# A change to a kernel

A Trainium2 kernel in raw Bass. Each change is traced through the code before it is run; then its result is given, and at the end why.

## The inputs

From the reference program:

~~~python
kernel_name = 'mk_adaln_d1_jaxref_r4_08ee38'
~~~

The reference program's inputs, by name, type and shape:

~~~text
L0_attn_x: float32 [4, 1024, 256]
L0_attn_wq: float32 [256, 256]
L0_attn_bq: float32 [256]
L0_attn_wk: float32 [256, 256]
L0_attn_bk: float32 [256]
L0_attn_wv: float32 [256, 256]
L0_attn_bv: float32 [256]
L0_attn_wg: float32 [256, 256]
L0_attn_bg: float32 [256]
L0_attn_wo: float32 [256, 256]
L0_attn_bo: float32 [256]
L0_attn_wd: float32 [16, 256]
L0_attn_bd: float32 [16]
L0_attn_gamma: float32 [256]
L0_attn_beta: float32 [256]
L0_ffn_norm_weight: float32 [256]
L0_ffn_router_w: float32 [8, 256]
L0_ffn_sw1: float32 [256, 1024]
L0_ffn_sb1: float32 [1024]
L0_ffn_sw2: float32 [1024, 256]
L0_ffn_sb2: float32 [256]
L0_ffn_ew1: float32 [8, 256, 1024]
L0_ffn_eb1: float32 [8, 1024]
L0_ffn_ew2: float32 [8, 1024, 256]
L0_ffn_eb2: float32 [8, 256]
L0_c: float32 [4, 256]
L0_wmod: float32 [256, 1536]
~~~

## The kernel

This version passes the check below. Parts that the changes do not touch are left out, as marked.

~~~python
from contextlib import ExitStack
import numpy as np
import concourse.bass as bass
from concourse import mybir
F32 = mybir.dt.float32
BF16 = mybir.dt.bfloat16
I32 = mybir.dt.int32
U32 = mybir.dt.uint32
ALU = mybir.AluOpType
ACT = mybir.ActivationFunctionType
AX = mybir.AxisListType
P = 128
B, T, E = 4, 1024, 256
H = 16
HD = E // H
NT = B * T // P
TB = T // P
KC = E // P
NE = 8
HID = 1024
HC = HID // P
GH = 4
HG = H // GH
NG = B * HG
QH = T // 512
LN2 = float(np.log(2.0))
# ... lines 27 to 31 left out
N_EXT = 9
ROWS_FAR = ROWS_NEAR + N_EXT
STEPS = 2 * QH * TB
BLOCKS = STEPS // 2
NMAX = GH * TB * 2
# ... lines 37 to 39 left out
OPEN = 1
SLOTS = 2 * B * T + NE * P
NTILE = SLOTS // P
def constants():
    f = np.float32
    k = np.arange(T)
    inv = (1.0 / 10000.0 ** (np.arange(0, HD, 2, dtype=f) / f(HD))).astype(f)
    ang = np.arange(T, dtype=f)[:, None] * inv[None, :]
    ang = np.concatenate([ang, ang], axis=-1).astype(f)
    d = np.arange(P) % HD
    cos = np.cos(ang)[:, d].T.astype(f)
    sin = (np.sin(ang)[:, d] * np.where(d % 2 == 0, -1.0, 1.0)[None, :]).T.astype(f)
    ident = np.eye(P, dtype=f)
    relu = np.maximum(np.arange(P)[:, None] - np.arange(P)[None, :], 0).astype(f)
    before = (np.arange(P)[:, None] < np.arange(P)[None, :]).astype(f)
    same_head = (np.arange(P)[:, None] // HD == np.arange(P)[None, :] // HD).astype(f) / f(HD)
# ... lines 56 to 62 stand in the diff
    place = np.broadcast_to((np.arange(2 * NT) + 1).astype(f), (P, 2 * NT)).copy()
# ... lines 64 to 70 stand in the diff
    def __init__(self, eng, sem, alone=None):
        self.eng, self.sem, self.n, self.base, self.alone = eng, sem, 0, 0, alone
    def start(self, base):
        self.base, self.n = base, 0
# ... lines 75 to 78 left out
    def apart(self, ins):
        self.n += 1
        ins.then_inc(self.sem, 1)
        self.eng.wait_ge(self.sem, self.alone(self.eng, self.base + self.n))
def build(nc, a, out, dbg=None, upto=99):
    ctx = ExitStack()
    with ctx:
        def sb(name, shape, dt=F32):
            return ctx.enter_context(nc.sbuf_tensor(name, shape, dt))
        def sem(name):
            return ctx.enter_context(nc.semaphore(name))
# ... lines 90 to 100 stand in the diff
        yS = dram("yS", [2 * B * T + SLOTS, E])
        bank = [ctx.enter_context(nc.psum_tensor(f"bank{i}", [P, 512], F32)) for i in range(4, 8)]
        score_ps = [ctx.enter_context(nc.psum_tensor(f"score{i}", [P, 2, 512], F32)) for i in range(2)]
        low = [score_ps[0][:, 0, :], score_ps[0][:, 1, :], score_ps[1][:, 0, :], score_ps[1][:, 1, :]]
        hib = [t[:, :] for t in bank]
        max_ps = hib[0:2]
        out_ps = hib[2:4]
# ... lines 108 to 116 left out
        smallT = sb("smallT", [P, 56 + NE * HC])
# ... lines 118 to 125 left out
        LDb = sb("LDb", [P, B * H])
        def region(e, k, n, dt=F32):
            ap = W[:, :, :, :].rearrange("p e w x -> p (e w x)")[:, e * 4096 + k:e * 4096 + k + n]
            return ap if dt == F32 else ap.bitcast(dt)
        stackQ = [region(4 + i, 0, 2048, BF16).rearrange("p (h t) -> p h t", h=GH) for i in range(4)]
        stackK = [region(4 + i, 2048, 2048, BF16).rearrange("p (h t) -> p h t", h=GH) for i in range(4)]
# ... lines 132 to 145 left out
        csT = sb("csT", [P, 2, T])
# ... lines 147 to 152 left out
        NTr = region(6, 0, 2048).rearrange("p (c t) -> p c t", c=KC)
        sw1 = region(6, 2048, 2048).rearrange("p (c h) -> p c h", c=KC)
        HT = region(7, 0, 4096).rearrange("p (c t) -> p c t", c=HC)
        GT2 = OT
# ... lines 157 to 163 stand in the diff
        st3 = sb("st3", [P, 4, 6])
        mvf = sb("mvf", [P, KC, 2])
        gst = sb("gst", [P, KC, 2])
        q3 = sb("q3", [P, 8, KC])
        stx = sb("stx", [P, TB, 6])
        mvx = sb("mvx", [P, TB, 2])
        q8 = sb("q8", [P, 8, TB])
        LG = sb("LG", [P, NT, NE])
# ... lines 172 to 191 stand in the diff
        Dec = [region(2, 2048 + 512 * i, 512).rearrange("p (h t) -> p h t", h=GH) for i in range(2)]
        Os = [region(3, 512 * i, 512) for i in range(2)]
        mp = sb("mp", [P, NMAX])
        mc = sb("mc", [P, NMAX // 2])
# ... lines 196 to 210 left out
        eidx = region(5, 0, 256).rearrange("p (t e) -> p t e", e=NE)
        before = region(5, 256, P)
        tile_no = region(5, 384, NTILE)
        lane = region(5, 1680, P)
        place = region(5, 1808, 2 * NT).rearrange("p (k t) -> p k t", k=2)
        part = region(5, 1872, 1)
        spare = region(4, 3640, NTILE)
        TC = 8
        one_a = [region(5, 2048 + 512 * i, 512, BF16).rearrange("p (j x) -> p j x", j=TC) for i in range(4)]
        one_b = [x.bitcast(BF16).rearrange("p (j v x) -> p j v x", j=TC, v=2) for x in
                 (region(5, 512, 576), region(5, 1088, 576), misc[:, :, :].rearrange("p k e -> p (k e)")[:, 0:576],
# ... lines 222 to 237 left out
        Xg = [misc[:, i, :] for i in range(2)]
        XT = [misc[:, 2 + i, :].rearrange("p (c t) -> p c t", c=KC) for i in range(2)]
# ... lines 240 to 242 left out
        s_cst = sem("constants_loaded")
# ... lines 244 to 247 left out
        s_wtr = sem("weights_transposed")
        s_wev = sem("weights_copied")
# ... lines 250 to 253 left out
        s_dve = sem("dve_chain")
# ... lines 255 to 259 left out
        s_proj = sem("projection_made")
        s_qkev = sem("qk_copied")
        s_vev = sem("v_copied")
# ... lines 263 to 274 left out
        s_zb = sem("decay_z")
        s_e16 = sem("decay_exp")
        s_pd = sem("decay_pd")
        s_ld = sem("log_decay")
        s_qe = sem("decay_rows")
        s_qeo = sem("decay_rows_stored")
        s_ldo = sem("log_decay_stored")
        s_ldb = sem("log_decay_loaded")
        s_kx = sem("key_rows_loaded")
        s_stk = [sem(f"stack_loaded{i}") for i in range(4)]
# ... lines 285 to 350 left out
        s_out = sem("x_stored")
        s_c5 = sem("dve_chain5")
        s_c4 = sem("rows_chain")
# ... lines 354 to 360 stand in the diff
                if eng not in count_reg:
                    count_reg[eng] = eng.alloc_register(f"count{len(count_reg)}")
                eng.reg_add(count_reg[eng], count, 0)
                count = count_reg[eng]
            eng.wait_ge(s_ones, 1)
            return count
# ... lines 367 to 369 left out
        def _(sp):
            for opened in (s_ldo, s_pout, s_gout, s_vout, s_qeo, s_od[0], s_od[1], s_mrow):
                sp.nop().then_inc(opened, OPEN)
            def first(dst, src):
                sp.dma_start(dst, src).then_inc(s_w, 16)
            def cst(dst, src):
                sp.dma_start(dst, src, allow_slow_non_contiguous=True).then_inc(s_cst, 16)
# ... lines 377 to 380 left out
            first(wdn[0:H, :], a["L0_attn_wd"])
            first(rwn[0:NE, :], a["L0_ffn_router_w"])
            first(ebn[0:NE * HC, :], a["L0_ffn_eb1"].rearrange("e (c p) -> (e c) p", p=P))
            for i, w in enumerate(("wq", "wk", "wv", "wg", "wo")):
# ... lines 385 to 388 left out
            for i, w in enumerate(("bq", "bk", "bg", "gamma", "beta")):
                col = (0, 2, 4, 8, 10)[i]
                cst(fcol[:, col:col + KC], a["L0_attn_" + w].rearrange("(c p) -> p c", p=P))
            cst(cosT, a["c_cos"])
# ... lines 393 to 398 stand in the diff
            cst(head_avg[:, :], a["c_head"])
            cst(sb1c[:, :], a["L0_ffn_sb1"].rearrange("(c p) -> p c", p=P))
            load_x(2)
            load_x(3)
            with sp.Fori(0, B) as b:
                for c in range(4):
                    w, oc = c // 2, c % 2
                    sp.wait_ge(s_p3, OPEN + 4 * b + c + 1)
                    sp.dma_start(qkS[bass.ds(b, 1), w, :, P * oc:P * oc + P, :].rearrange("o k p t -> p (o k) t"),
                                 pb[:, c, :, :]).then_inc(s_pout, 16)
                sp.wait_ge(s_gate, OPEN + 4 * b + 4)
                for oc in range(KC):
                    sp.dma_start(gS[bass.ds(b, 1), P * oc:P * oc + P, :].rearrange("o p t -> p (o t)"),
                                 gz[:, 2 * oc:2 * oc + 2, :].rearrange("p n t -> p (n t)")).then_inc(s_gout, 16)
                sp.wait_ge(s_vev, OPEN + 4 * b + 4)
# ... lines 414 to 426 stand in the diff
            sp.wait_ge(s_qeo, OPEN + 48 * B)
            for i in range(4):
                for h in range(GH):
                    sp.dma_start(stackK[i][ROW_M:ROWS_FAR, h, :], a["c_kext"].bitcast(BF16)).then_inc(s_kx, 16)
            def load_stack(b, hg):
                for j in range(6):
                    for w, part, st in ((0, Q_PART[j], stackQ[hg]), (1, K_PART[j], stackK[hg])):
# ... lines 434 to 440 stand in the diff
                sp.wait_ge(s_mx, MSEQ * (g + 1) + 2)
                st = stackQ[place_max.hg]
                sp.dma_start(st[ROW_M:ROW_M + 1, :, :].rearrange("o h (q t) -> o (h q) t", t=P), mrow[:, :]).then_inc(s_mrow, 16)
            def store_out(b, hg, qh):
                g = base_of(b) + hg
                sp.wait_ge(s_oev, 2 * g + qh + 3)
                for i in range(GH):
                    f0 = (GH * hg + i) * HD
                    sp.dma_start(sS[bass.ds(b, 1), GH * hg + i, 512 * qh:512 * qh + 512],
                                 Os[qh][32 * i + HD:32 * i + HD + 1, :]).then_inc(s_od[qh], 16)
                    sp.dma_start(oS[bass.ds(b, 1), f0:f0 + HD, 512 * qh:512 * qh + 512].rearrange("o p t -> p (o t)"),
# ... lines 452 to 480 left out
            def load3(b):
                sp.dma_start(OT, oS[bass.ds(b, 1), :, :].rearrange("o (c p) t -> p (o c) t", p=P)).then_inc(s_ot, 16)
                for h in range(H):
                    sp.dma_start(RB[HD * (h % 8):HD * (h % 8) + HD, h // 8, :],
                                 rS[bass.ds(b, 1), h, :].broadcast_to([HD, T])).then_inc(s_rb, 16)
                sp.dma_start(GT, gS[bass.ds(b, 1), :, :].rearrange("o (c p) t -> p (o c) t", p=P)).then_inc(s_ot, 16)
            def guarded(b, last):
                for hg in range(HG):
# ... lines 489 to 494 left out
                    if last and hg == 3:
# ... lines 496 to 500 left out
                        sp.dma_start(sb2_row, a["L0_ffn_sb2"].unsqueeze(0).broadcast_to([P, E])).then_inc(s_sw, 16)
                        sp.dma_start(nw_row, a["L0_ffn_norm_weight"].unsqueeze(0).broadcast_to([P, E])).then_inc(s_sw, 16)
# ... lines 503 to 506 left out
            def body3(b, last):
# ... lines 508 to 511 left out
                sp.dma_start(nS[bass.ds(b * T, T), :].rearrange("(t p) e -> p t e", p=P), H2).then_inc(s_nst, 16)
# ... lines 513 to 525 left out
            sp.dma_start(region(5, 0, 256), a["c_eidx"]).then_inc(s_rc, 16)
            sp.dma_start(before, a["c_before"]).then_inc(s_rc, 16)
            sp.dma_start(tile_no, a["c_tile"]).then_inc(s_rc, 16)
            sp.dma_start(lane, a["c_lane"]).then_inc(s_rc, 16)
            sp.dma_start(place.rearrange("p k t -> p (k t)"), a["c_place"]).then_inc(s_rc, 16)
            sp.dma_start(part, a["c_part"]).then_inc(s_rc, 16)
            sp.dma_start(spare, a["c_spare"]).then_inc(s_rc, 16)
# ... lines 533 to 536 left out
            sp.dma_start(eb2r.rearrange("p e o -> p (e o)"),
                         a["L0_ffn_eb2"].rearrange("e o -> (e o)").unsqueeze(0).broadcast_to([P, NE * E])).then_inc(s_eb2, 16)
# ... lines 539 to 547 left out
            def load_results(b):
                for k in range(2):
                    sp.dma_start(Yb[b % 2][k], yS[(k * B + b) * T:(k * B + b) * T + T, :].rearrange("(t p) e -> p t e", p=P)).then_inc(s_yl[b % 2], 16)
# ... lines 551 to 559 left out
        def _(pool):
            g = nc.gpsimd
            for opened in (s_cosm, s_dec, s_qe):
                pool.nop().then_inc(opened, OPEN)
# ... lines 564 to 570 stand in the diff
                    pool.wait_ge(s_qkev, 8 * b + 2 * c + 2)
                    if c:
                        pool.wait_ge(s_rr, OPEN + 4 * b + c)
                    g.tensor_tensor(rope_1[:, c % 2, :], qs[:, c, :], cosT, ALU.mult).then_inc(s_cosm, 1)
                    if c:
                        pool.wait_ge(s_p1, 4 * b + c)
                        g.tensor_tensor(rope_r[:, (c - 1) % 2, :], rope_r[:, (c - 1) % 2, :], pb[:, c - 1, 0, :], ALU.subtract).then_inc(s_r1, 1)
                pool.wait_ge(s_p1, 4 * b + 4)
                g.tensor_tensor(rope_r[:, 1, :], rope_r[:, 1, :], pb[:, 3, 0, :], ALU.subtract).then_inc(s_r1, 1)
                pool.wait_ge(s_ld, b + 1)
                pool.wait_ge(s_qeo, apart(pool, OPEN + 48 * b))
                chain.apart(g.tensor_scalar(qc, qrow, lt[:, 9:10], None, ALU.mult))
                chain(g.tensor_copy(qeb[:, 3, :], qc))
# ... lines 584 to 591 stand in the diff
                done = 0
                for s in range(STEPS):
                    qh, kt, hp = s // 16, s % 16 // 2, s % 2
                    if kt // 4 == qh:
                        if s == 0:
                            pool.wait_ge(s_dect, GH * (gr + 1))
# ... lines 598 to 604 left out
            def pool3(b):
                chain.start(POOL3 + 2 * b)
                bb = bass.ds(b, 1)
                if not isinstance(b, int):
                    pool.wait_ge(s_g2e, apart(pool, OPEN + 4 * b - 4))
                chain.apart(g.tensor_tensor(gabo, rows[:, 0, bb, :].rearrange("p o e -> p (o e)"), bo_row[:, :], ALU.mult))
                xb = X[:, bass.ds(b * TB, TB), :]
                g.tensor_tensor(xb, xb, gabo.unsqueeze(1).broadcast_to([P, TB, E]), ALU.add).then_inc(s_xbo, 1)
                pool.wait_ge(s_h2, b + 1)
                chain.apart(g.tensor_tensor(gbsb, rows[:, 3, bb, :].rearrange("p o e -> p (o e)"), sb2_row, ALU.mult))
                g.tensor_tensor(xb, xb, gbsb.unsqueeze(1).broadcast_to([P, TB, E]), ALU.add).then_inc(s_xsb, 1)
            POOL3 = B * POOL_CH
# ... lines 617 to 621 left out
            def stage_indices(dst, src, tile, count):
                g.tensor_copy(dst[:, :], src[:, bass.ds(tile, 4)]).then_inc(s_gi, 1)
                pool.wait_ge(s_gi, apart(pool, count) if not isinstance(count, int) else count)
# ... lines 625 to 642 left out
            def pool5(it, last):
# ... lines 644 to 649 left out
                for u in range(4):
                    if not last:
                        if u >= 2:
                            pool.wait_ge(s_xtr, apart(pool, OPEN + 4 * it + 3 + u))
                        gather(u)
                    pool.wait_ge(s_y, apart(pool, 4 * it + u + 1))
# ... lines 656 to 662 left out
        def _(act):
# ... lines 664 to 666 left out
            act.wait_ge(s_wev, 6)
            s.activation(cE, smallT[:, 48:56].rearrange("p (c b) -> p c b", c=KC), ACT.Exp, scale=-1.0).then_inc(s_ce, 1)
            for n in range(8):
                b, half = n // 2, n % 2
                act.wait_ge(s_mod, n + 2)
                s.copy(rows[:, 2 * half:2 * half + 2, b, :], low[n % 4].rearrange("p (k e) -> p k e", k=2)).then_inc(s_rowc, 1)
            act.wait_ge(s_cst, 16 * N_CST)
            with act.Fori(0, B) as b:
                for half in range(2):
                    for fc in range(KC):
                        n = 2 * half + fc
                        act.wait_ge(s_tr, apart(act, OPEN + 4 * b + n + 1))
                        if n == 0:
                            act.wait_ge(s_proj, OPEN + 17 * b)
                            act.wait_ge(s_mean, apart(act, OPEN + b))
                            act.wait_ge(s_modc, 1)
                        s.activation(hT[:, fc, 512 * half:512 * half + 512], low[n][:, :], ACT.Identity,
                                     bias=modT[:, fc, bass.ds(b, 1)], scale=modT[:, 2 + fc, bass.ds(b, 1)],
                                     accum_out=hsum[:, 2 * fc + half:2 * fc + half + 1]).then_inc(s_hT, 1)
                def part1(c):
# ... lines 687 to 689 left out
                    s.copy(pb[:, c, 0, :], rope_r[:, c % 2, :]).then_inc(s_p1, 1)
                def part2(c):
                    act.wait_ge(s_r1, 4 * b + c + 1)
                    s.copy(pb[:, c, 1, :], rope_r[:, c % 2, :]).then_inc(s_p2, 1)
# ... lines 694 to 700 stand in the diff
                    s.activation(qs[:, c, 512 * half:512 * half + 512], hib[j % 4], ACT.Identity,
# ... lines 702 to 712 stand in the diff
                    s.activation(gz[:, j - 8, :], hib[j % 4], ACT.Silu, bias=fcol[:, 4 + oc:5 + oc]).then_inc(s_gate, 1)
                part2(1)
                part1(2)
# ... lines 716 to 725 stand in the diff
            act.wait_ge(s_vout, OPEN + 16 * B)
            act.wait_ge(s_proj, OPEN + 17 * B)
            def out_copy(gr, qh):
                act.wait_ge(s_pv, BLOCKS * gr + 8 * qh + 8 + 4)
                act.wait_ge(s_od[qh], OPEN + 128 * gr)
                s.copy(Os[qh], out_ps[qh]).then_inc(s_oev, 1)
            def act_slot(b, hg):
                gr = base_of(b) + hg
                for i in range(GH):
                    hcol = b * H + (GH * hg + i)
                    s.activation(Dec[hg % 2][:, i, :], relu_t[:, :], ACT.Exp, scale=LDb[:, bass.ds(hcol, 1)]).then_inc(s_dect, 1)
                for st in range(STEPS):
                    act.wait_ge(s_s, STEPS * gr + st + 1)
                    act.wait_ge(s_pv, BLOCKS * gr + st // 2 + 1)
                    s.activation(Pb[st % PRING], score_ps[st % 2][:, :, :], ACT.Exp).then_inc(s_exp, 1)
# ... lines 741 to 745 left out
            with act.Fori(0, B) as b:
                for hg in range(HG):
                    if hg < 2:
                        act.wait_ge(s_dec, apart(act, OPEN + 16 * base_of(b)))
                    else:
                        act.wait_ge(s_dec, apart(act, OPEN + 16 * (base_of(b) + hg - 1)))
                    act_slot(b, hg)
            def act_shared(b):
                for half in range(2):
                    for hc in range(HC):
# ... lines 756 to 759 left out
                        s.activation(HT[:, hc, :], hib[n % 2], ACT.Relu, bias=sb1c[:, hc:hc + 1]).then_inc(s_relu, 1)
            def act3b(b):
                for n in range(4):
                    act.wait_ge(s_ntr, 4 * b + n + 1)
                    half, fc = n // 2, n % 2
                    s.copy(NTr[:, fc, 512 * half:512 * half + 512], low[n]).then_inc(s_nT, 1)
# ... lines 766 to 771 left out
            s.activation(PR.rearrange("p t e -> p (t e)"), LG[:, :, :].rearrange("p t e -> p (t e)"), ACT.Exp, scale=-1.0).then_inc(s_ex4, 1)
            act_shared(B - 1)
            def x_copy(i, it, u):
# ... lines 775 to 777 left out
                s.copy(XT[u % 2].rearrange("p c t -> p (c t)"), hib[2 + u % 2][:, 0:KC * P]).then_inc(s_xT, 1)
            def relu(i, u, e):
                act.wait_ge(s_htr, apart(act, i + 1))
                if not (isinstance(i, int) and i < 2):
                    act.wait_ge(s_d, apart(act, i - 1))
                for hc in range(HC):
                    s.activation(Ht[u % 2][:, hc, :], low[2 + hc // 4][:, P * (hc % 4):P * (hc % 4) + P], ACT.Relu,
                                 bias=smallT[:, bass.ds(e * HC + 56 + hc, 1)]).then_inc(s_hr, 1)
            def act5(it, first, last):
                for u in range(4):
                    i = 4 * it + u
                    e = act.value_load(ET[0:1, bass.ds(i, 1)], min_val=0, max_val=NE - 1)
# ... lines 790 to 799 left out
            with act.Fori(0, B // 2) as ib:
                for j in range(2):
                    act.wait_ge(s_yl[j], apart(act, 32 * ib + 32))
                    for t in range(TB):
                        ins = s.activation(Yb[j][0][:, t, :], Yb[j][0][:, t, :], ACT.Identity, scale=WG[:, 0, bass.ds(2 * TB * ib + TB * j + t, 1)])
                    ins.then_inc(s_w0, 1)
        @block.vector
        def _(dve):
            v = nc.vector
            for opened in (s_p3, s_vev, s_rr, s_g2e, s_mean, s_zb, s_g2m, s_mc):
                dve.nop().then_inc(opened, OPEN)
            chain = Chain(dve, s_dve)
            for i in range(5):
                dve.wait_ge(s_wtr, i + 1)
# ... lines 814 to 819 stand in the diff
            chain(v.tensor_tensor(scT, smallT[:, 48:56].rearrange("p (c b) -> p c b", c=KC), cE, ALU.mult))
            dve.wait_ge(s_ones, 1)
            for c in range(KC):
# ... lines 823 to 832 left out
            def statistics(b):
# ... lines 834 to 837 left out
                chain(ins)
                for t in range(TB * b, TB * b + TB):
                    ins = v.bn_aggr(mv1[:, t, :], st6[:, t, :])
                chain(ins)
                chain(v.tensor_scalar(tmpA[:, tiles], mv1[:, tiles, 1], 1e-5, None, ALU.add))
                rsqrt(chain, rst1[:, tiles], tmpB[:, tiles], tmpA[:, tiles])
            statistics(0)
            dve.wait_ge(s_mod, 1)
            v.tensor_copy(modT[:, 0:2, :], hib[2][:, 0:8].rearrange("p (n b) -> p n b", n=2)).then_inc(s_dve, 1)
            chain.n += 1
            v.tensor_scalar(modT[:, 2:4, :], hib[2][:, 8:16].rearrange("p (n b) -> p n b", n=2), 1.0, None, ALU.add).then_inc(s_modc, 1)
            statistics(1)
            dve.wait_ge(s_cst, 16 * N_CST)
            chain(v.tensor_scalar(fcol[:, 0:2], fcol[:, 0:2], 0.25, None, ALU.mult))
            chain(v.memset(Vx[:, :, :, HD:32], 1.0))
            base1 = chain.n
            def normalise(b):
                for t in range(TB):
# ... lines 856 to 858 left out
                    v.tensor_scalar(xh[:, t, :], X[:, bass.ds(tt, 1), :].rearrange("p o e -> p (o e)"),
                                    mv1[:, bass.ds(tt, 1), 0], rst1[:, bass.ds(tt, 1)],
                                    ALU.subtract, ALU.mult).then_inc(s_xh, 1)
            def batch(b, base, last):
                chain.start(base)
                dve.wait_ge(s_hT, OPEN + 4 * b + 4)
                chain(v.tensor_tensor(mean2[:, :], hsum[:, 0:4:2], hsum[:, 1:4:2], ALU.add))
                v.tensor_scalar(mean2[:, :], mean2[:, :], 1.0 / T, None, ALU.mult).then_inc(s_mean, 1)
# ... lines 867 to 872 stand in the diff
                    chain(v.tensor_tensor(rope_s[:, c % 2, :], rope_s[:, c % 2, :], sinT, ALU.mult))
                    dve.wait_ge(s_cosm, OPEN + 4 * b + c + 1)
                    if c >= 2:
                        rest2(c - 2)
                        dve.wait_ge(s_p3, OPEN + 4 * b + c - 1)
                    else:
                        dve.wait_ge(s_p3, OPEN + 4 * b)
# ... lines 880 to 912 stand in the diff
            normalise(0)
            base1 = chain.n
            batch(0, base1, False)
            assert chain.n == per1
            statistics(2)
            statistics(3)
            base2 = chain.base + chain.n - per1
# ... lines 920 to 948 left out
            def invert(b0, b1, count):
                dve.wait_ge(s_sums, count)
                v.reciprocal(sums[:, b0:b1, :], sums[:, b0:b1, :]).then_inc(s_inv, 1)
            ch3 = Chain(dve, s_c3, apart)
            def front_a(b):
# ... lines 954 to 959 left out
                ch3.apart(ins)
# ... lines 961 to 966 left out
            def front_b(b):
# ... lines 968 to 970 left out
                v.tensor_copy(gst[:, :, :].rearrange("p c k -> p (c k)"), hib[0][:, 0:4]).then_inc(s_gst, 1)
                dve.wait_ge(s_gst, b + 1)
                ch3(v.tensor_tensor(q3[:, 0, :], gst[:, :, 0], gst[:, :, 0], ALU.mult))
                ch3(v.tensor_tensor(q3[:, 1, :], gst[:, :, 1], q3[:, 0, :], ALU.subtract))
# ... lines 975 to 978 left out
                ch3(v.tensor_tensor(q3[:, 4, :], fcol[:, 10:12], q3[:, 4, :], ALU.subtract))
# ... lines 980 to 985 left out
            def tail(b):
# ... lines 987 to 989 left out
                for n in range(4):
                    dve.wait_ge(s_wo, 4 * b + n + 1)
                    u = U[:, n % 2, :].rearrange("p (t e) -> p t e", t=2)
                    v.tensor_tensor(u, low[n][:, :].rearrange("p (t e) -> p t e", t=2),
                                    rows[:, 0, bass.ds(b, 1), :].broadcast_to([P, 2, E]), ALU.mult).then_inc(s_woev, 1)
                    dve.wait_ge(s_woev, 4 * b + n + 1)
                    xx = X[:, bass.ds(b * TB + 2 * n, 2), :]
# ... lines 997 to 999 left out
                ch3.apart(ins)
                for t in range(TB):
                    ins = v.bn_stats(stx[:, t, :], X[:, bass.ds(b * TB + t, 1), :].rearrange("p o e -> p (o e)"))
                ch3.apart(ins)
# ... lines 1004 to 1010 left out
                cb, sbr = (rows[:, k, bass.ds(b, 1), :].rearrange("p o e -> p (o e)") for k in (2, 1))
                for t in range(TB):
                    ins = v.scalar_tensor_tensor(H2[:, t, :], X[:, bass.ds(b * TB + t, 1), :].rearrange("p o e -> p (o e)"),
                                                 mvx[:, t, 0:1], cb, ALU.subtract, ALU.mult)
# ... lines 1015 to 1018 left out
                ch3.apart(ins)
                for t in range(TB):
                    ins = v.bn_stats(stx[:, t, :], H2[:, t, :])
                ch3.apart(ins)
# ... lines 1023 to 1034 left out
            def dve_shared(b, n0, n1):
                dve.wait_ge(s_xsb, b + 1)
                for n in range(n0, n1):
                    dve.wait_ge(s_g2, OPEN + 4 * b + n + 1)
                    u = U[:, n % 2, :].rearrange("p (t e) -> p t e", t=2)
                    v.tensor_tensor(u, hib[2 + n % 2].rearrange("p (t e) -> p t e", t=2),
                                    rows[:, 3, bass.ds(b, 1), :].broadcast_to([P, 2, E]), ALU.mult).then_inc(s_g2m, 1)
# ... lines 1042 to 1044 left out
            def dve3b(b):
                dve.wait_ge(s_lg, b + 1)
                v.tensor_copy(LG[:, bass.ds(b * TB, TB), :].rearrange("p t e -> p (t e)"), hib[3][:, 0:TB * NE]).then_inc(s_lgc, 1)
# ... lines 1048 to 1098 left out
            c5(v.reciprocal(sm, sm))
# ... lines 1100 to 1103 left out
            c5(v.tensor_copy(TOT.rearrange(flat), low[1][:, 0:NT * NE]))
# ... lines 1105 to 1107 left out
            c5(v.tensor_tensor(EXC, CUM.rearrange("p e t -> p t e"), TOT, ALU.subtract))
# ... lines 1109 to 1111 left out
            c5(v.tensor_tensor(tslot, tinc, ntf, ALU.subtract))
            c5(v.tensor_scalar(tslot, tslot, float(P), None, ALU.mult))
            c5(v.tensor_tensor(EXC, EXC, tslot.unsqueeze(1).broadcast_to([P, NT, NE]), ALU.add))
            c5(v.tensor_tensor(POS.rearrange(flat), low[0][:, 0:NT * NE], EXC.rearrange(flat), ALU.add))
# ... lines 1116 to 1127 left out
            def slot_marks(c):
# ... lines 1129 to 1132 left out
                c5(v.tensor_tensor(one_a[c % 4], lane.unsqueeze(1).broadcast_to([P, TC, P]),
                                   RF[:, k, t0:t0 + TC].unsqueeze(2).broadcast_to([P, TC, P]), ALU.is_equal))
                c5(v.tensor_tensor(ob[:, :, 1, :], tile_no.unsqueeze(1).broadcast_to([P, TC, NTILE]),
                                   QF[:, k, t0:t0 + TC].unsqueeze(2).broadcast_to([P, TC, NTILE]), ALU.is_equal))
                c5(v.tensor_scalar(ob[:, :, 0, :], ob[:, :, 1, :], part[:, 0:1], None, ALU.mult))
                v.tensor_tensor(ob[:, :, 1, :], ob[:, :, 1, :], place[:, k, t0:t0 + TC].unsqueeze(2).broadcast_to([P, TC, NTILE]), ALU.mult).then_inc(s_ob, 1)
# ... lines 1139 to 1147 left out
            c5(v.tensor_copy(sums4, low[2][:, 0:2 * NTILE]))
            c5(v.scalar_tensor_tensor(dest, sums4[:, NTILE:2 * NTILE], float(P), sums4[:, 0:NTILE], ALU.mult, ALU.add))
            c5(v.scalar_tensor_tensor(unused, sums4[:, NTILE:2 * NTILE], 0.5, spare, ALU.is_lt, ALU.mult))
# ... lines 1151 to 1153 left out
            c5(v.tensor_scalar(unused, token, float(B * T), float(-B * T), ALU.is_ge, ALU.mult))
# ... lines 1155 to 1157 left out
            def hidden(i, u):
                for half in range(2):
# ... lines 1160 to 1162 left out
                    v.tensor_copy(Hn[u % 2][:, 512 * half:512 * half + 512], low[half]).then_inc(s_hn, 1)
            def result(i, it, u, e):
# ... lines 1165 to 1169 left out
                v.tensor_tensor(Yt[u % 2], hib[u % 2][:, 0:E], eb2r[:, bass.ds(e, 1), :].rearrange("p o e -> p (o e)"), ALU.add).then_inc(s_y, 1)
            def dve5(it, last):
                for u in range(4):
                    i = 4 * it + u
                    e = dve.value_load(ET[0:1, bass.ds(i, 1)], min_val=0, max_val=NE - 1)
# ... lines 1175 to 1184 left out
            with dve.Fori(0, B // 2) as ib:
                for j in range(2):
                    y0, y1 = Yb[j]
                    dve.wait_ge(s_w0, 2 * ib + j + 1)
                    for t in range(TB):
                        ins = v.scalar_tensor_tensor(y1[:, t, :], y1[:, t, :], WG[:, 1, bass.ds(2 * TB * ib + TB * j + t, 1)], y0[:, t, :], ALU.mult, ALU.add)
                    ins.then_inc(s_c6, 1)
                    dve.wait_ge(s_c6, 4 * ib + 2 * j + 1)
                    v.tensor_tensor(y1, y1, rows[:, 3, bass.ds(2 * ib + j, 1), :].broadcast_to([P, TB, E]), ALU.mult).then_inc(s_c6, 1)
                    dve.wait_ge(s_c6, 4 * ib + 2 * j + 2)
                    xx = X[:, bass.ds(2 * TB * ib + TB * j, TB), :]
                    v.tensor_tensor(xx, xx, y1, ALU.add).then_inc(s_fin, 1)
        @block.tensor
        def _(pe):
            t = nc.tensor
            for opened in (s_g2, s_xtr, s_tr, s_proj):
                pe.nop().then_inc(opened, OPEN)
            pe.wait_ge(s_w, 16 * N_W)
            banks = low + hib
# ... lines 1204 to 1208 left out
            for src, n, col in ((wdn, H, 0), (rwn, NE, 32), (cn, B, 48)):
                for c in range(KC):
                    ins = t.transpose(hib[1][:, col + n * c:col + n * c + n], src[0:n, P * c:P * c + P], ident[0:n, 0:n])
            ins = t.transpose(hib[1][:, 56:56 + NE * HC], ebn[0:NE * HC, :], ident[0:NE * HC, 0:NE * HC])
            ins.then_inc(s_wtr, 1)
            pe.wait_ge(s_sc, 8)
            pe.wait_ge(s_wev, 6)
            pe.wait_ge(s_wm, 16)
            for n in range(4):
                for c in range(KC):
                    ins = t.matmul(hib[2][:, 4 * n:4 * n + 4], wmod[:, c, P * n:P * n + P], scT[:, c, :], start=c == 0, stop=c == KC - 1)
            ins.then_inc(s_mod, 1)
            for n in range(8):
                b, half = n // 2, n % 2
                if n >= 4:
                    pe.wait_ge(s_rowc, n - 3)
                for c in range(KC):
                    ins = t.matmul(low[n % 4], scB[:, c, b, :], wmod[:, c, 512 + 512 * half:1024 + 512 * half], start=c == 0, stop=c == KC - 1)
# ... lines 1227 to 1232 stand in the diff
                    w, oc, half = (0, 1, 3)[j // 4], j % 4 // 2, j % 2
                    for c in range(KC):
                        ins = t.matmul(dst, wT[:, w, c, P * oc:P * oc + P], hT[:, c, 512 * half:512 * half + 512], start=c == 0, stop=c == KC - 1)
                elif j < 16:
                    for k in range(2):
                        tt = 2 * (j - 12) + k
                        for c in range(KC):
# ... lines 1240 to 1246 stand in the diff
                    for fc in range(KC):
                        n = 2 * half + fc
                        for k in range(4):
                            tt = 4 * half + k
# ... lines 1251 to 1269 stand in the diff
            pe.wait_ge(s_vev, OPEN + 4 * B)
            pe.wait_ge(s_zb, OPEN + B)
            pe.wait_ge(s_kx, 16 * 16)
            pe.nop().then_inc(s_pv, 4)
            def max_scores(gr, hg, x, uses):
                h, qt, kh = x // 16, x % 16 // 2, x % 2
                if x == 0:
                    pe.wait_ge(s_stk[hg], 16 * 13 * uses)
# ... lines 1278 to 1297 left out
            def weigh(gr, hg, blk):
# ... lines 1299 to 1305 left out
                for i in range(GH):
# ... lines 1307 to 1310 left out
            def head_stats(b):
                pe.wait_ge(s_fst, b + 1)
                t.matmul(hib[0][:, 0:4], head_avg[:, :], mvf[:, :, :].rearrange("p c k -> p (c k)"), start=True, stop=True).then_inc(s_gmm, 1)
            def pe_slot(b, hg, last):
# ... lines 1315 to 1321 left out
                def max_here(place):
                    while nxt and done[0] < max_items(place):
# ... lines 1324 to 1348 left out
            def pe3(b):
                pe.wait_ge(s_gt, b + 1)
                for n in range(4):
                    if n == 0:
                        pe.wait_ge(s_nT, 4 * b)
                    for k in range(2):
                        tt = 2 * n + k
                        for c in range(KC):
                            ins = t.matmul(low[n][:, E * k:E * k + E], OT[:, c, P * tt:P * tt + P], wT[:, 4, c, :], start=c == 0, stop=c == KC - 1)
                    ins.then_inc(s_wo, 1)
            def pe_shared(b, between=lambda place: None):
                pe.wait_ge(s_sw, 64)
                pe.wait_ge(s_gst, b + 2 if not isinstance(b, int) else B)
                for half in range(2):
                    for hc in range(HC):
# ... lines 1364 to 1368 left out
                        for c in range(KC):
                            ins = t.matmul(hib[n % 2], sw1[:, c, P * hc:P * hc + P], NTr[:, c, 512 * half:512 * half + 512], start=c == 0, stop=c == KC - 1)
# ... lines 1371 to 1373 left out
                    for m in range(2):
# ... lines 1375 to 1380 left out
                        for k in range(2):
                            for hc in range(HC):
                                ins = t.matmul(hib[2 + n % 2][:, E * k:E * k + E], HT[:, hc, P * (2 * m + k):P * (2 * m + k) + P], sw2[:, hc, :],
# ... lines 1384 to 1386 left out
            def pe3b(b):
                pe.wait_ge(s_n, b + 1)
                pe.wait_ge(s_woev, 4 * b + 4)
                for n in range(4):
                    half, fc = n // 2, n % 2
                    for k in range(4):
                        ins = t.transpose(low[n][:, P * k:P * k + P], H2[:, 4 * half + k, P * fc:P * fc + P], ident[:, :])
# ... lines 1394 to 1414 left out
            def counts():
# ... lines 1416 to 1419 left out
                t.matmul(low[1][:, 0:NT * NE], ones[:, :], mm, start=True, stop=True).then_inc(s_pe4, 1)
# ... lines 1421 to 1510 left out
~~~

## The check

Each version is built for the chip and then run in the instruction-level simulator with its race detector on. The run must end, and the outputs must be finite and agree with the reference within bounds. A version can fail by a data race, a semaphore race, a deadlock, NaN or inf, wrong values, a read of memory that it has not written, or a refusal by the build. The simulator fills memory that was never written with NaN and refuses most reads of bytes that still belong to an earlier tile.

## Change 1, to the kernel above

~~~diff
--- before.py
+++ after.py
@@ -56,7 +56,7 @@
     hi, lo = (k // 8 * 8).astype(f), (k % 8).astype(f)
     one = np.ones(T, f)
     kext = (np.stack([one] + [hi] * 3 + [lo] * 3 + [one] * 3).view(np.uint32) >> 16).astype(np.uint16)
-    qrow = np.broadcast_to(k.astype(f), (H, T)).copy()
+    qrow = (np.arange(P)[:, None] % TB * P + np.arange(P)[None, :]).astype(f)
     eidx = np.broadcast_to(np.tile(np.arange(NE) - NE, NT).astype(f), (P, NT * NE)).copy()
     tile = np.broadcast_to(np.arange(NTILE).astype(f), (P, NTILE)).copy()
     lane = np.broadcast_to(np.arange(P).astype(f), (P, P)).copy()
@@ -64,7 +64,9 @@
     part = np.arange(P).astype(f)[:, None].copy()
     spare = (np.arange(NTILE)[None, :] * P + np.arange(P)[:, None] + P + 2 * B * T).astype(f)
     return {"c_cos": cos, "c_sin": np.ascontiguousarray(sin), "c_ident": ident, "c_relu": relu, "c_before": before,
-            "c_head": same_head, "c_kext": kext, "c_qrow": qrow, "c_lane": lane, "c_place": place, "c_part": part, "c_spare": spare, "c_eidx": eidx, "c_tile": tile}
+            "c_head": same_head, "c_kext": kext, "c_qrow": qrow, "c_eight": (np.arange(P)[None, :] // TB == np.arange(H)[:, None]).astype(f), "c_lane": lane, "c_place": place, "c_part": part, "c_spare": spare, "c_eidx": eidx, "c_tile": tile}
+ORDER = [0, 1, 2, 3, 16] + list(range(4, 16))
+PROJECTED = {j: n + 1 for n, j in enumerate(ORDER)}
 def max_items(place):
     return min(NMAX, -(-NMAX * (place + 1) // PLACES))
 class Chain:
@@ -90,11 +92,11 @@
         def dram(name, shape, dt=F32):
             return nc.dram_tensor(name, shape, dt).ap() if not dbg else nc.dram_tensor(name, shape, dt, kind="ExternalOutput").ap()
         qkS = dram("qkS", [B, 2, 3, E, T], BF16)
-        qeS = dram("qeS", [B, H, N_EXT, T], BF16)
+        qeS = dram("qeS", [B, N_EXT, H, T], BF16)
         vS = dram("vS", [B, P, TB, H * 32])
         gS = dram("gS", [B, E, T])
         oS = dram("oS", [B, E, T])
-        ldS = dram("ldS", [B, H])
+        ldS = dram("ldS", [B, H, TB])
         sS = dram("sS", [B, H, T])
         rS = dram("rS", [B, H, T])
         nS = dram("nS", [B * T, E])
@@ -157,7 +159,9 @@
         U = wT[:, 0:2, :, :].rearrange("p w c e -> p w (c e)")
         sums = wT[:, 2, :, :].rearrange("p c e -> p (c e)").rearrange("p (b x) -> p b x", b=B)
         misc = sb("misc", [P, 4, E])
-        qrow = misc[0:H, :, :].rearrange("p k e -> p (k e)")
+        qrow = misc[:, 0, 0:P]
+        eight = misc[0:H, 0, P:2 * P]
+        wdr = misc[:, 1, :].rearrange("p (c h q) -> p c h q", c=KC, h=H)
         mag, sgn = wT[:, 3, 0, :], wT[:, 3, 1, :]
         gabo, gbsb, sb2_row, nw_row = (misc[:, i, :] for i in range(4))
         sb1c = sb("sb1c", [P, HC])
@@ -172,20 +176,20 @@
         xh = region(2, 0, 2048).rearrange("p (t e) -> p t e", t=TB)
         hT = region(2, 2048, 2048).rearrange("p (c t) -> p c t", c=KC)
         qs = region(3, 0, 4096).rearrange("p (c t) -> p c t", c=4)
-        gz = region(4, 0, 2048).rearrange("p (n t) -> p n t", n=4)
+        gz = region(1, 0, 2048).rearrange("p (n t) -> p n t", n=4)
         Vx = region(5, 0, 4096).rearrange("p (t h c) -> p t h c", t=TB, h=H)
         pb = region(6, 0, 4096 + 2048, BF16).rearrange("p (c k t) -> p c k t", c=4, k=3)
         qe = W[:, 7, 1, :].bitcast(BF16)
         rope_s = region(0, 0, 2048).rearrange("p (k t) -> p k t", k=2)
         rope_1 = region(0, 2048, 2048).rearrange("p (k t) -> p k t", k=2)
         rope_r = region(7, 2048, 2048).rearrange("p (k t) -> p k t", k=2)
-        qeb = region(1, 0, 3072, BF16)[0:H].rearrange("p (r t) -> p r t", r=6)
-        qc = region(1, 3072, 1024)[0:H]
+        qeb = region(1, 3200, 384, BF16).rearrange("p (r x) -> p r x", r=6)
+        qc = region(1, 3072, P)
         hsum = sb("hsum", [P, 4])
         mean2 = sb("mean2", [P, 2])
         bd16 = sb("bd16", [H, 1])
-        lt = sb("lt", [H, 16])
-        l3 = sb("l3", [H, 3], BF16)
+        lt = sb("lt", [P, 16])
+        l3 = sb("l3", [P, 3], BF16)
         Pb = [region(0, 1024 * i, 1024).rearrange("p (h t) -> p h t", h=2) for i in range(4)] + \
              [region(1, 1024 * i, 1024).rearrange("p (h t) -> p h t", h=2) for i in range(4)]
         Vst = [region(2, 1024 * i, 1024).rearrange("p (t c) -> p t c", t=TB) for i in range(2)]
@@ -354,7 +358,7 @@
         s_rows = sem("rows_ready")
         s_c6 = sem("dve_chain6")
         block = ctx.enter_context(nc.Block())
-        N_W, N_CST = 10, 14
+        N_W, N_CST = 10, 15
         count_reg = {}
         def apart(eng, count):
             if not isinstance(count, int):
@@ -393,6 +397,7 @@
             cst(sinT, a["c_sin"])
             cst(bv_row[:, :], a["L0_attn_bv"].unsqueeze(0).broadcast_to([P, E]))
             cst(bd16[:, :], a["L0_attn_bd"].unsqueeze(1))
+            cst(eight, a["c_eight"])
             cst(qrow, a["c_qrow"])
             cst(bo_row[:, :], a["L0_attn_bo"].unsqueeze(0).broadcast_to([P, E]))
             cst(relu_t[:, :], a["c_relu"])
@@ -414,13 +419,13 @@
                 sp.dma_start(vS[bass.ds(b, 1), :, :, :].rearrange("o p t c -> p (o t) c"),
                              Vx.rearrange("p t h c -> p t (h c)")).then_inc(s_vout, 16)
                 sp.wait_ge(s_ld, b + 1)
-                sp.dma_start(ldS[bass.ds(b, 1), :].rearrange("o h -> h o"), lt[:, 8:9]).then_inc(s_ldo, 16)
+                sp.dma_start(ldS[bass.ds(b, 1), :, :].rearrange("o h q -> (h q) o"), lt[:, 8:9]).then_inc(s_ldo, 16)
                 sp.wait_ge(s_qe, OPEN + b + 1)
                 for r0, r1, src in ((0, 3, 0), (3, 6, 0), (6, 9, 3)):
-                    sp.dma_start(qeS[bass.ds(b, 1), :, r0:r1, :].rearrange("o h r t -> h (o r) t"),
+                    sp.dma_start(qeS[bass.ds(b, 1), r0:r1, :, :].rearrange("o r h (q x) -> (h q) (o r) x", x=P),
                                  qeb[:, src:src + 3, :]).then_inc(s_qeo, 16)
             sp.wait_ge(s_ldo, OPEN + 16 * B)
-            sp.dma_start(LDb[:, :], ldS.rearrange("b h -> (b h)").unsqueeze(0).broadcast_to([P, B * H])).then_inc(s_ldb, 16)
+            sp.dma_start(LDb[:, :], ldS.rearrange("b h q -> (b h) q")[:, 0:1].rearrange("x o -> o x").broadcast_to([P, B * H]), allow_slow_non_contiguous=True).then_inc(s_ldb, 16)
             sp.wait_ge(s_pout, OPEN + 64 * B)
             sp.wait_ge(s_gout, OPEN + 32 * B)
             sp.wait_ge(s_vout, OPEN + 16 * B)
@@ -434,7 +439,7 @@
                         src = qkS[bass.ds(b, 1), w, part, 64 * hg:64 * hg + 64, :].rearrange("o (h d) t -> d (o h) t", d=HD)
                         sp.dma_start(st[16 * j:16 * j + 16, :, :], src).then_inc(s_stk[hg], 16)
                 sp.dma_start(stackQ[hg][ROWS_NEAR:ROWS_FAR, :, :],
-                             qeS[bass.ds(b, 1), GH * hg:GH * hg + GH, :, :].rearrange("o h r t -> r (o h) t")).then_inc(s_stk[hg], 16)
+                             qeS[bass.ds(b, 1), :, GH * hg:GH * hg + GH, :].rearrange("o r h t -> r (o h) t")).then_inc(s_stk[hg], 16)
             def load_v(b, hg):
                 sp.dma_start(Vst[hg % 2], vS[bass.ds(b, 1), :, :, P * hg:P * hg + P].rearrange("o p t c -> p (o t) c")).then_inc(s_vld[hg % 2], 16)
             def place_max(g):
@@ -564,7 +569,7 @@
             chain = Chain(pool, s_pool, apart)
             g.memset(ones[:, :], 1.0).then_inc(s_ones, 1)
             pool.wait_ge(s_cst, 16 * N_CST)
-            POOL_CH = 8
+            POOL_CH = 6
             with pool.Fori(0, B) as b:
                 chain.start(b * POOL_CH)
                 for c in range(4):
@@ -584,8 +589,7 @@
                 chain.apart(g.tensor_tensor(qc, qc, qeb[:, 3, :], ALU.subtract))
                 chain(g.tensor_copy(qeb[:, 4, :], qc))
                 chain.apart(g.tensor_tensor(qeb[:, 5, :], qc, qeb[:, 4, :], ALU.subtract))
-                for i in range(3):
-                    chain.apart(g.tensor_copy(qeb[:, i, :], l3[:, i:i + 1].to_broadcast([H, T])))
+                chain(g.tensor_copy(qeb[:, 0:3, :], l3[:, :].unsqueeze(2).broadcast_to([P, 3, P])))
                 g.nop().then_inc(s_qe, 1)
             def pool_slot(b, hg):
                 gr = base_of(b) + hg
@@ -694,7 +698,7 @@
                 for j in range(8):
                     c, half = j // 2, j % 2
                     w, oc = c // 2, c % 2
-                    act.wait_ge(s_proj, OPEN + 17 * b + j + 1)
+                    act.wait_ge(s_proj, OPEN + 17 * b + PROJECTED[j])
                     if j == 0:
                         act.wait_ge(s_rr, OPEN + 4 * b)
                         act.wait_ge(s_cosm, OPEN + 4 * b)
@@ -702,11 +706,15 @@
                                  bias=fcol[:, 2 * w + oc:2 * w + oc + 1], scale=0.25 if w == 0 else 1.0).then_inc(s_qkev, 1)
                     if j == 5:
                         part1(0)
+                        act.wait_ge(s_zb, OPEN + b + 1)
+                        s.activation(lt[:, 1:2], lt[:, 0:1], ACT.Exp, scale=-1.0).then_inc(s_e16, 1)
                     if j == 7:
                         part2(0)
                         part1(1)
+                        act.wait_ge(s_pd, b + 1)
+                        s.activation(lt[:, 3:4], lt[:, 2:3], ACT.Exp, scale=-8.0 * LN2).then_inc(s_e16, 1)
                 for j in range(8, 12):
-                    act.wait_ge(s_proj, OPEN + 17 * b + j + 1)
+                    act.wait_ge(s_proj, OPEN + 17 * b + PROJECTED[j])
                     if j == 8:
                         act.wait_ge(s_gout, OPEN + 32 * b)
                     oc = (j - 8) // 2
@@ -716,10 +724,6 @@
                 part2(2)
                 part1(3)
                 part2(3)
-                act.wait_ge(s_zb, OPEN + b + 1)
-                s.activation(lt[:, 1:2], lt[:, 0:1], ACT.Exp, scale=-1.0).then_inc(s_e16, 1)
-                act.wait_ge(s_pd, b + 1)
-                s.activation(lt[:, 3:4], lt[:, 2:3], ACT.Exp, scale=-8.0 * LN2).then_inc(s_e16, 1)
             act.wait_ge(s_ldb, 16)
             act.wait_ge(s_pout, OPEN + 64 * B)
             act.wait_ge(s_qeo, OPEN + 48 * B)
@@ -814,6 +818,7 @@
                 v.tensor_copy(wT[:, i, :, :].rearrange("p c e -> p (c e)"), (low + hib)[i]).then_inc(s_wev, 1)
             dve.wait_ge(s_wtr, 6)
             v.tensor_copy(smallT[:, :], hib[1][:, 0:56 + NE * HC]).then_inc(s_wev, 1)
+            chain(v.tensor_copy(wdr, smallT[:, 0:KC * H].rearrange("p (c h) -> p c h", c=KC).unsqueeze(3).broadcast_to([P, KC, H, TB])))
             dve.wait_ge(s_ce, 1)
             chain(v.tensor_scalar(cE, cE, 1.0, None, ALU.add))
             chain(v.reciprocal(cE, cE))
@@ -867,6 +872,19 @@
                 def rest2(c):
                     dve.wait_ge(s_p2, 4 * b + c + 1)
                     v.tensor_tensor(pb[:, c, 2, :], rope_r[:, c % 2, :], pb[:, c, 1, :], ALU.subtract).then_inc(s_p3, 1)
+                def log_decay(b):
+                    dve.wait_ge(s_e16, 2 * b + 2)
+                    chain(v.tensor_scalar(lt[:, 5:6], lt[:, 3:4], -2.0 ** -5, 1.0, ALU.mult, ALU.add))
+                    chain(v.tensor_scalar(lt[:, 6:7], lt[:, 5:6], -1.0, 1.0, ALU.mult, ALU.add))
+                    chain(v.tensor_scalar(lt[:, 7:8], lt[:, 6:7], 1.0 / 7, 1.0 / 6, ALU.mult, ALU.add))
+                    for k in (5, 4, 3, 2, 1):
+                        chain(v.tensor_scalar(lt[:, 7:8], lt[:, 7:8], lt[:, 6:7], 1.0 / k, ALU.mult, ALU.add))
+                    chain(v.tensor_tensor(lt[:, 9:10], lt[:, 7:8], lt[:, 6:7], ALU.mult))
+                    chain(v.tensor_scalar(lt[:, 8:9], lt[:, 9:10], -1.0, None, ALU.mult))
+                    chain(v.tensor_copy(l3[:, 0:1], lt[:, 8:9]))
+                    chain(v.tensor_tensor(lt[:, 10:11], lt[:, 8:9], l3[:, 0:1], ALU.subtract))
+                    chain(v.tensor_copy(l3[:, 1:2], lt[:, 10:11]))
+                    v.tensor_tensor(l3[:, 2:3], lt[:, 10:11], l3[:, 1:2], ALU.subtract).then_inc(s_ld, 1)
                 for c in range(4):
                     dve.wait_ge(s_qkev, apart(dve, 8 * b + 2 * c + 2))
                     chain(v.stream_shuffle(rope_s[:, c % 2, :], qs[:, c, :], [i ^ 1 for i in range(32)]))
@@ -880,33 +898,25 @@
                     v.tensor_tensor(rope_r[:, c % 2, :], rope_1[:, c % 2, :], rope_s[:, c % 2, :], ALU.add).then_inc(s_rr, 1)
                     if c == 1 and not last:
                         normalise(b + 1)
+                    if c == 0:
+                        dve.wait_ge(s_proj, OPEN + 17 * b + PROJECTED[16])
+                        dve.wait_ge(s_ldo, OPEN + 16 * b)
+                        dve.wait_ge(s_qe, OPEN + b)
+                        v.tensor_copy(lt[:, 0:1], low[0][:, 0:1]).then_inc(s_zb, 1)
+                    if c == 1:
+                        dve.wait_ge(s_e16, 2 * b + 1)
+                        chain(v.tensor_scalar(lt[:, 4:5], lt[:, 1:2], 1.0, None, ALU.add))
+                        v.reciprocal(lt[:, 2:3], lt[:, 4:5]).then_inc(s_pd, 1)
+                    if c == 2:
+                        log_decay(b)
                 for n in range(4):
-                    dve.wait_ge(s_proj, OPEN + 17 * b + 12 + n + 1)
+                    dve.wait_ge(s_proj, OPEN + 17 * b + PROJECTED[12 + n])
                     if n == 0:
                         dve.wait_ge(s_vout, OPEN + 16 * b)
                     for k in range(2):
                         ins = v.tensor_tensor(Vx[:, 2 * n + k, :, 0:HD], hib[n][:, E * k:E * k + E].rearrange("p (h d) -> p h d", h=H),
                                               bv_row[:, :].rearrange("p (h d) -> p h d", h=H), ALU.add)
                     ins.then_inc(s_vev, 1)
-                dve.wait_ge(s_proj, OPEN + 17 * b + 17)
-                dve.wait_ge(s_ldo, OPEN + 16 * b)
-                dve.wait_ge(s_qe, OPEN + b)
-                v.tensor_tensor(lt[:, 0:1], hib[0][0:H, 0:1], bd16[:, :], ALU.add).then_inc(s_zb, 1)
-                dve.wait_ge(s_e16, 2 * b + 1)
-                chain(v.tensor_scalar(lt[:, 4:5], lt[:, 1:2], 1.0, None, ALU.add))
-                v.reciprocal(lt[:, 2:3], lt[:, 4:5]).then_inc(s_pd, 1)
-                dve.wait_ge(s_e16, 2 * b + 2)
-                chain(v.tensor_scalar(lt[:, 5:6], lt[:, 3:4], -2.0 ** -5, 1.0, ALU.mult, ALU.add))
-                chain(v.tensor_scalar(lt[:, 6:7], lt[:, 5:6], -1.0, 1.0, ALU.mult, ALU.add))
-                chain(v.tensor_scalar(lt[:, 7:8], lt[:, 6:7], 1.0 / 7, 1.0 / 6, ALU.mult, ALU.add))
-                for k in (5, 4, 3, 2, 1):
-                    chain(v.tensor_scalar(lt[:, 7:8], lt[:, 7:8], lt[:, 6:7], 1.0 / k, ALU.mult, ALU.add))
-                chain(v.tensor_tensor(lt[:, 9:10], lt[:, 7:8], lt[:, 6:7], ALU.mult))
-                chain(v.tensor_scalar(lt[:, 8:9], lt[:, 9:10], -1.0, None, ALU.mult))
-                chain(v.tensor_copy(l3[:, 0:1], lt[:, 8:9]))
-                chain(v.tensor_tensor(lt[:, 10:11], lt[:, 8:9], l3[:, 0:1], ALU.subtract))
-                chain(v.tensor_copy(l3[:, 1:2], lt[:, 10:11]))
-                v.tensor_tensor(l3[:, 2:3], lt[:, 10:11], l3[:, 1:2], ALU.subtract).then_inc(s_ld, 1)
                 rest2(2)
                 rest2(3)
             per1 = 1 + 8 + 1 + 3 + 5 + 2 + 3
@@ -1227,6 +1237,7 @@
                 ins.then_inc(s_mod, 1)
             pe.wait_ge(s_rowc, 8)
             pe.wait_ge(s_modc, 1)
+            pe.wait_ge(s_cst, 16 * N_CST)
             def project(b, j):
                 dst = hib[j % 4]
                 if j < 12:
@@ -1240,7 +1251,8 @@
                             ins = t.matmul(dst[:, E * k:E * k + E], hT[:, c, P * tt:P * tt + P], wT[:, 2, c, :], start=c == 0, stop=c == KC - 1)
                 else:
                     for c in range(KC):
-                        ins = t.matmul(dst[0:H, 0:1], smallT[:, H * c:H * c + H], mean2[:, c:c + 1], start=c == 0, stop=c == KC - 1)
+                        ins = t.matmul(low[0][:, 0:1], wdr[:, c, :, :].rearrange("p h q -> p (h q)"), mean2[:, c:c + 1], start=c == 0, stop=False)
+                    ins = t.matmul(low[0][:, 0:1], eight, bd16[:, :], start=False, stop=True)
                 ins.then_inc(s_proj, 1)
             with pe.Fori(0, B) as b:
                 for half in range(2):
@@ -1251,19 +1263,18 @@
                             pe.wait_ge(s_xh, TB * b + tt + 1)
                             if n == 0 and k == 0:
                                 pe.wait_ge(s_hT, OPEN + 4 * b)
+                                pe.wait_ge(s_zb, OPEN + b)
                             ins = t.transpose(low[n][:, P * k:P * k + P], xh[:, tt, P * fc:P * fc + P], ident[:, :])
                         ins.then_inc(s_tr, 1)
-                for j in range(17):
+                for j in ORDER:
                     if j == 0:
                         pe.wait_ge(s_hT, OPEN + 4 * b + 4)
                         pe.wait_ge(s_vev, OPEN + 4 * b)
-                        pe.wait_ge(s_zb, OPEN + b)
                     elif 4 <= j < 12:
                         pe.wait_ge(s_qkev, 8 * b + j - 3)
                     elif 12 <= j < 16:
                         pe.wait_ge(s_gate, OPEN + 4 * b + j - 11)
                     elif j == 16:
-                        pe.wait_ge(s_vev, OPEN + 4 * b + 1)
                         pe.wait_ge(s_mean, OPEN + b + 1)
                     project(b, j)
             pe.wait_ge(s_hT, OPEN + 4 * B)
~~~

### Trace

**Step 1. Hunks in order.**
- `qrow` becomes [128, 128]. A new constant `c_eight` is [16, 128]. `ORDER` and `PROJECTED` are new.
- `qeS` becomes [B, N_EXT, H, T] and `ldS` becomes [B, H, TB].
- `qrow`, `eight` and `wdr` are views of `misc`, columns 0:128, 128:256 and 256:512.
- `gz` moves to region 1, 0:2048. `qc` is at 3072:3200 and `qeb` at 3200:3584. `lt` and `l3` take 128 partitions.
- `N_CST` goes from 14 to 15, with one more `cst(eight, ...)`.
- The DMAs of `ldS`, `qeS`, `LDb` and the stacks are re-patterned.
- Pool: `POOL_CH` is 6, and one broadcast copy replaces three.
- Act: waits use `PROJECTED`, and the two decay Exps move behind j = 5 and j = 7.
- DVE: a copy into `wdr` is added after the `smallT` copy. The decay work moves into the c loop.
- PE: a wait on `s_cst` is added. Projection 16 goes to `low[0]` with a bias matmul, and its `s_zb` wait moves to the transposes.

**Step 2. Sizes and shapes.**
`wdr` holds 2·16·8 = 256 values, exactly `misc[:, 1, :]`. `qeb` holds 384 fp32 words = 768 bf16 = 6·128. The `qeS` store merges h (step 1024) with q (step 128), 16·8 = 128 rows, each of 128 positions. Partition 8h+q carries positions 128q onward, which is what `qrow` gives with `% TB * P`. The `LDb` source picks q = 0 of each (b, h), 64 values, as `LDb` needs. These agree.

**Step 3. Does projection order keep its counts?**
`ORDER` gives j = 0..3 → 1..4, 16 → 5, 4 → 6, and 15 → 17. The total per batch stays 17. At j = 4, PE waits for `s_qkev` 8b+1, so `hib[0]` has been evacuated. At j = 12 it waits for `s_gate` OPEN+4b+1, the evacuation of j = 8. At j = 0 of the next batch it waits for `s_vev` OPEN+4b, all four V copies. The bank ring holds without the old wait at 16.

**Step 4. Is `low[0]` free for projection 16?**
PE waits `s_mean` OPEN+b+1. DVE gives that after `dve.wait_ge(s_hT, OPEN + 4 * b + 4)`, so act has read all four low banks. The next writer is the transpose of batch b+1, behind `pe.wait_ge(s_zb, OPEN + b)`, met by the copy to `lt[:, 0:1]`. The group is start, accumulate, accumulate with stop, and no other group opens in that bank meanwhile. Operands are K=128, M=128, N=1, then K=16 with both operands at partition 0. `eight` and `bd16` are covered by `pe.wait_ge(s_cst, 16 * N_CST)`. The bank is ordered on both sides.

**Step 5. Can the moved decay steps deadlock?**
Batch 0: DVE c=0 needs `s_qkev` 2, then makes rr, then waits `s_proj` for count 5, which PE reaches once the mean exists. `s_zb` follows. Act after j=5 does part1(0), waits `s_zb` OPEN+1, and gives `s_e16` = 1. DVE c=1 gives rr, runs `normalise(1)`, waits for 1 and gives `s_pd`. Act at j=7 does part2(0) and part1(1) before waiting on `s_pd`. DVE c=2 calls `rest2(0)`, which needs part2(0), already past. `log_decay` then waits `s_e16` 2, given after `s_pd`. At c=3 `rest2(1)` needs part2(1), after the gates, which wait only for PE and `s_gout`. For b=3, `s_ldo` OPEN+48 and `s_qe` OPEN+3 come from batch 2, and neither depends on batch 3. No cycle appears. The waits inside `normalise` are left out.

**Step 6. Chain counts.**
DVE per batch: 1 mean, 8 in the c loop, 1, then 3, 5, 2, 3 = 23, equal to `per1`. Pool: qc, copy 3, subtract, copy 4, subtract, broadcast copy = 6 = `POOL_CH`. Both match.

**Step 7. Does `gz` in region 1 collide with `Pb[4]` and `Pb[5]`?**
Act's list of waits after the loop has no `s_gout`. However, act writes `Pb[4]` only after `s_s`, which PE gives after the stack loads. SP issues those after `sp.wait_ge(s_gout, OPEN + 32 * B)`. Order is carried through `s_stk` and `s_s`. Within phase 1, `qc` and `qeb` start at 3072, past `gz`, and act's `s_gout` OPEN+32b guards the rewrite.

**Step 8. Who writes the bytes that the new `wdr` copy reads?**
The neighbours on DVE are:
`dve.wait_ge(s_wtr, 6)`
`v.tensor_copy(smallT[:, :], hib[1][:, 0:56 + NE * HC]).then_inc(s_wev, 1)`
`chain(v.tensor_copy(wdr, smallT[:, 0:KC * H]...))`
`dve.wait_ge(s_ce, 1)`

The first copy writes `smallT` 0:120. The next instruction reads `smallT` 0:32. Could `chain(...)` wait before the copy? Its body is left out, but its argument, the instruction, is emitted before the call is entered, so any wait it adds comes after. No `dve.wait_ge(s_wev, 6)` lies between, and `s_wtr` 6 was met before the write.

Before the change the next DVE reader of `smallT` was the `scT` product. It stood behind `s_ce`, which act gives only after `act.wait_ge(s_wev, 6)`. That wait vouched for the write; the new reader stands ahead of it.

Is DVE's queue order enough? The Trainium skill's VectorE page says that the drain between operations does not make a same-engine read after write safe. It reports stale tails without a semaphore, and one intervening DVE op as a cure. Here there is no intervening op. The writer is a PSUM-source copy of 120 columns and the reader takes the first 32, so actual staleness is less certain, but nothing formal orders the pair. The kernel elsewhere waits on its own semaphore after such writes, as in `dve.wait_ge(s_gst, b + 1)` after the `gst` copy. This is an unordered read after write, present once on every schedule.

**Step 9. The remaining new accesses.**
PE reads `wdr` behind `s_mean`, which DVE issues long after the chained copy has completed. The writes of `eight` and `qrow` land in `misc` columns disjoint from `wdr`. `lt[:, 0:1]` is rewritten behind `s_ldo` and `s_qe`. The last `l3` column is covered by `s_ld` for Pool. These are ordered.

**Step 10. Weighing.**
Projection order, bank reuse, chain counts, region 1 and the DRAM layouts all hold. The one fault is the `wdr` copy reading `smallT` directly behind its writer on DVE with no semaphore wait. It comes in the preamble, before any value could reach an output. The forecast is a data race on `smallT`, reported by the race detector.

Verdict before the run: it fails with a data race (chance of passing: 7 in 100).

### Result

The version failed with a data race.

~~~text
RaceCondition: Single-core race (core 0)
READ(smallT) without proper synchronization with prior op WRITE(smallT) which is DVE instruction #6, but this READ is only synchronized with DVE instructions through #0.
Prior Instruction I-4190 : DVE TensorCopy wait:S[weights_transposed]>=6 out=[dt.float32@smallT_set:[[120, 128], [1, 120]]] in=[dt.float32@bank5_set:[[512, 128], [1, 120]]]  update:S[weights_copied]++1
Current Instruction I-4191 : DVE TensorCopy out=[dt.float32@misc_set+256:[[1024, 128], [1, 256]]] in=[dt.float32@smallT_set:[[120, 128], [1, 32], [0, 8]]]  update:S[dve_chain]++1
~~~

## Why change 1 failed

Another version passed the same check. Against the failing version:

~~~diff
--- before.py
+++ after.py
@@ -818,6 +818,7 @@
                 v.tensor_copy(wT[:, i, :, :].rearrange("p c e -> p (c e)"), (low + hib)[i]).then_inc(s_wev, 1)
             dve.wait_ge(s_wtr, 6)
             v.tensor_copy(smallT[:, :], hib[1][:, 0:56 + NE * HC]).then_inc(s_wev, 1)
+            dve.wait_ge(s_wev, 6)
             chain(v.tensor_copy(wdr, smallT[:, 0:KC * H].rearrange("p (c h) -> p c h", c=KC).unsqueeze(3).broadcast_to([P, KC, H, TB])))
             dve.wait_ge(s_ce, 1)
             chain(v.tensor_scalar(cE, cE, 1.0, None, ALU.add))
~~~

The added `chain(v.tensor_copy(wdr, smallT[:, 0:KC * H]...))` stands directly behind `v.tensor_copy(smallT[:, :], hib[1][:, 0:56 + NE * HC]).then_inc(s_wev, 1)` on DVE, with no wait between. The message names this pair: I-4190 writes `smallT` and raises `weights_copied`; I-4191 reads 32 columns of it repeated 8 times, yet is synchronized with DVE only through #0. Its only printed attachment is the update of `dve_chain`, which comes too late to order its own read.

The earlier DVE reader of `smallT`, the `scT` product, was protected in the passing kernel by `dve.wait_ge(s_ce, 1)`: act raises `s_ce` only after `act.wait_ge(s_wev, 6)`. The new reader was placed ahead of that wait.

The repair's `dve.wait_ge(s_wev, 6)` cures it. `s_wev` gets five increments from the weight copies and the sixth from the `smallT` copy, so 6 means that write has completed.

The rule comes from the message and from the Trainium skill's VectorE page: the drain does not make a same-engine read after write safe without a semaphore. That page measured stale reads on trn2 for adjacent operations. Its tail example covers the last columns, while this reader takes the first 32 of 120, so whether a chip would return stale bytes here is unclear and not run.

The trace in hindsight. The forecast was right, and by the true cause. Step 8 decided it: it asked who vouches for `smallT` before the `wdr` copy, and found the `s_ce` wait standing behind the new reader. Its numbers recount correctly: 120 columns written, 32 read, six increments of `s_wev`. Step 6 gives 23 on DVE and 6 on Pool, and both agree with `per1` and `POOL_CH`. Step 8 reasoned about the left-out body of `chain`; the message shows no wait on the reader, which settles that doubt. Step 5 left the waits in `normalise` open; the passing version keeps these lines, so no deadlock arises in the simulator. Step 7's path through `s_s` rests partly on left-out PE lines.

To carry over. When a new DVE read is inserted right behind the DVE write of the same tensor, look for the semaphore wait that vouched for the write to the older readers, and check that it stands before the new one.
